# A change to a kernel

A Trainium2 kernel in raw Bass. Each change is traced through the code before it is run; then its result is given, and at the end why.

## The inputs

From the reference program:

~~~python
kernel_name = 'mk_decoder_postln_d1_seqx_r4_f02ba1'
~~~

The reference program's inputs, by name, type and shape:

~~~text
x: float32 [16, 256, 256]
ctx_1024: float32 [16, 256, 256]
itok_BxSx2_0_63: int32 [16, 256, 2]
L0_attn_qkv_weight: float32 [768, 256]
L0_attn_proj_weight: float32 [256, 256]
L0_attn_proj_bias: float32 [256]
L0_xattn_Wq: float32 [256, 256]
L0_xattn_Wk: float32 [256, 256]
L0_xattn_Wv: float32 [256, 256]
L0_xattn_Wo: float32 [256, 256]
L0_xattn_bo: float32 [256]
L0_ffn_U1: float32 [256, 64]
L0_ffn_V1: float32 [64, 1024]
L0_ffn_b1: float32 [1024]
L0_ffn_U2: float32 [1024, 64]
L0_ffn_V2: float32 [64, 256]
L0_ffn_b2: float32 [256]
~~~

## The kernel

This version passes the check below. Parts that the changes do not touch are left out, as marked.

~~~python
from contextlib import ExitStack
import numpy as np
import concourse.bass as bass
from concourse import mybir
F32 = mybir.dt.float32
F32R = mybir.dt.float32r
F16 = mybir.dt.float16
I32 = mybir.dt.int32
U32 = mybir.dt.uint32
ALU = mybir.AluOpType
ACT = mybir.ActivationFunctionType
AX = mybir.AxisListType
P = 128
B, T, C = 16, 256, 256
TT = T // P
CC = C // P
H1, D1 = 32, 8
G1 = P // D1
H2, D2 = 16, 16
PR = 2 * D2
TR = P // 2
SR = PR + D2
NB = 3
HEADS = [8 * c + 2 * e + 4 * s + f for c in range(CC) for e in range(2) for s in range(2) for f in range(2)]
NQ = 8
HC = 4
HP = 32
VW = P + G1
R, F = 64, 1024
FB = 512
NFB = B * T // FB
NF = F // P
SCALE = float(D2) ** -0.5
LN_EPS = 1e-5
DEN_EPS = 1e-15
MAX_UNIT = 256.0
MAX_CLAMP = 1.6e7
MAGIC = 1.5 * 2.0 ** 23
TWO_PI = 2 * np.pi
PI_A = 6.28125
PI_B = float(np.float32(np.float32((TWO_PI - PI_A) * 2 ** 20).round() / 2 ** 20))
PI_C = float(np.float32(TWO_PI - PI_A - PI_B))
HALF_PI = float(np.float32(np.pi / 2))
PI_LOW = 3.1415925
def wait(eng, sem, value):
    if not isinstance(value, int) or value > 0:
        eng.wait_ge(sem, value)
def build(nc, a):
    ctx = ExitStack()
    with ctx:
        def sb(name, shape, dt=F32):
            return ctx.enter_context(nc.sbuf_tensor(name, shape, dt))
        def pb(name, shape, dt=F32):
            return ctx.enter_context(nc.psum_tensor(name, shape, dt))
        def sem(name):
            return ctx.enter_context(nc.semaphore(name))
        def parts(name, shape):
            return sb(name + "_h", shape, F32R), sb(name + "_l", shape, F32R)
# ... lines 59 to 66 left out
        w_d2 = parts("w_d2", [P, C])
        w_u1 = sb("w_u1", [P, CC, 2 * R])
        w_u2 = sb("w_u2", [P, NF, R])
# ... lines 70 to 77 left out
        minus_half = sb("minus_half", [P, TT])
# ... lines 79 to 93 left out
        xs_fm = parts("xs_fm", [P, CC, T])
# ... lines 95 to 100 left out
        lin_tm = sb("lin_tm", [P, TT, C])
# ... lines 102 to 129 left out
        att_raw = sb("att_raw", [P, CC, T])
        y2 = sb("y2", [P, TT, C])
        stage_d2 = y2[:, 0]
        st2 = sb("st2", [P, TT, 6])
        mv2 = sb("mv2", [P, TT, 2])
        ve2 = sb("ve2", [P, TT])
        rs2 = sb("rs2", [P, TT])
        x2_tm = sb("x2_tm", [P, TT, C])
        x2_fm = sb("x2_fm", [P, CC, T])
        p_hi = sb("p_hi", [P, T], F32R)
        gel = early.rearrange("p (g t) -> p g t", t=FB)
        qf_fm = [t[:].rearrange("p c t -> p (c t)") for t in xs_fm]
        x2_blk = x_tm
        y3 = x_fm
        st3 = sb("st3", [P, 2, TT, 6])
        mv3 = sb("mv3", [P, 2, TT, 2])
        ve3 = sb("ve3", [P, 2, TT])
        nm3 = sb("nm3", [P, 2, TT])
        rs3 = sb("rs3", [P, 2, TT])
        y_out = c_fm
        SC = [pb(f"SC{i}", [P, HC, T]) for i in range(2)]
        FR = [pb(f"FR{i}", [P, 512]) for i in range(2)]
        BK = [pb(f"BK{i}", [P, 512]) for i in range(2)]
        s_stage = [sem(f"s_stage{i}") for i in range(10)]
        s_early_const = sem("s_early_const")
        s_w_rest = sem("s_w_rest")
        s_b_p1, s_b_o2, s_b_ff2 = sem("s_b_p1"), sem("s_b_o2"), sem("s_b_ff2")
        s_pos = sem("s_pos")
# ... lines 158 to 167 left out
        s_x2_in = [sem(f"s_x2_in{i}") for i in range(2)]
        s_out = [sem(f"s_out{i}") for i in range(2)]
# ... lines 170 to 176 left out
        s_x1_hi, s_p_hi, s_qf_hi = sem("s_x1_hi"), sem("s_p_hi"), sem("s_qf_hi")
# ... lines 178 to 183 left out
        s_wo_mm, s_x2t_mm, s_p_mm = map(sem, ("s_wo_mm", "s_x2t_mm", "s_p_mm"))
        s_h_mm, s_u2_mm, s_ff_mm = map(sem, ("s_h_mm", "s_u2_mm", "s_ff_mm"))
        s_q1_ev, s_kv1_ev, s_k2_ev, s_v2_ev, s_vk_ev, s_lin_ev = map(
            sem, ("s_q1_ev", "s_kv1_ev", "s_k2_ev", "s_v2_ev", "s_vk_ev", "s_lin_ev"))
        s_lint_ev, s_proj_ev, s_x1t_ev, s_q2_ev = map(sem, ("s_lint_ev", "s_proj_ev", "s_x1t_ev", "s_q2_ev"))
        s_max, s_shift_ev, s_exp = map(sem, ("s_max", "s_shift_ev", "s_exp"))
        s_pvc_ev, s_pvd_ev = sem("s_pvc_ev"), sem("s_pvd_ev")
        s_att_ev, s_attt_ev, s_wo_ev, s_x2t_ev, s_p_ev = map(
            sem, ("s_att_ev", "s_attt_ev", "s_wo_ev", "s_x2t_ev", "s_p_ev"))
        s_gelu, s_qf_ev, s_y3 = map(sem, ("s_gelu", "s_qf_ev", "s_y3"))
        s_q_part, s_k_part = sem("s_q_part"), sem("s_k_part")
        s_q_rot, s_k_rot = sem("s_q_rot"), sem("s_k_rot")
        s_k_rope, s_q_rope = sem("s_k_rope"), sem("s_q_rope")
        s_lin_den = sem("s_lin_den")
        s_shift_part, s_shift = sem("s_shift_part"), sem("s_shift")
        s_rden2 = sem("s_rden2")
        s_st1, s_mv1, s_ve1 = sem("s_st1"), sem("s_mv1"), sem("s_ve1")
        s_st2, s_mv2, s_ve2 = sem("s_st2"), sem("s_mv2"), sem("s_ve2")
        s_st3, s_mv3, s_ve3 = sem("s_st3"), sem("s_mv3"), sem("s_ve3")
        s_rs1, s_rs2, s_rs3 = sem("s_rs1"), sem("s_rs2"), sem("s_rs3")
        s_mr1 = sem("s_mr1")
        s_xb, s_x1, s_x1b, s_x2, s_x2b, s_y = map(sem, ("s_xb", "s_x1", "s_x1b", "s_x2", "s_x2b", "s_y"))
        s_apart = sem("s_apart")
        def wait_apart(eng, sem, value):
            wait(eng, sem, value)
            eng.sem_inc(s_apart, 1)
        N_W_REST = 5
        N_K_DMA, N_Q_DMA = 4, 2
        def on(i):
            return 0 <= i < B
        LAST = B - 1
        S1_GROUPS = (0, 2, 1, 3)
        def flat(ap):
            return ap.rearrange("p a b -> p (a b)")
# ... lines 218 to 223 left out
        N_STAGED = [16, 16, 16, 16, 16, 16, 16, 16, 32, 32]
        KV1, KV1_C1, Q1, K2, V2, P1, Q2, O2, V1, DD2 = range(10)
        N_DVE_LO = 6
        SA, SB = SC
# ... lines 228 to 231 left out
        def _(sp):
            def load_x_fm(m):
                wait(sp, s_xs, m - 1)
                sp.dma_start(x_fm[:, m % 2], a["x_fm"][m]).then_inc(s_x_fm[m % 2], 16)
            def load_x_tm(m):
                wait(sp, s_proj_ev, m - 1)
                sp.dma_start(x_tm[:, m % 2], a["x_tm"][m]).then_inc(s_x_tm[m % 2], 16)
            def load_c(m):
                wait(sp, s_cs, m - 1)
                sp.dma_start(c_fm[:, m % 2], a["c_fm"][m]).then_inc(s_c_fm[m % 2], 16)
            def place_k(n):
                sp.wait_ge(s_k_rope, n + 1)
                wait(sp, s_s2_mm, NQ * (n - 2))
                for e in range(2):
                    for s in range(2):
# ... lines 247 to 251 left out
            def place_q(n):
                sp.wait_ge(s_q_rope, n + 1)
                grp = q_grp[n % NB][:].rearrange("p (c e) t -> p e c t", e=2)
                for s in range(2):
                    src, dst = TR * s + PR, TR * s
                    sp.dma_start(grp[dst:dst + PR, 1], grp[src:src + PR, 0]).then_inc(s_q_placed[n % NB], 16)
            def stage_in(k, dst, name):
                sp.dma_start(dst, a[name]).then_inc(s_stage[k], 16)
# ... lines 260 to 290 left out
            def tables_in(lo, hi, done):
                for i, dst in enumerate((cos_t, sin_t)):
                    sp.dma_start(dst[:, lo:hi], a["rope"][i].rearrange("c h f n -> (c h f) n")[:, lo:hi].unsqueeze(0)
                                 .broadcast_to([8, D2, hi - lo])).then_inc(done, 16)
            def tables_of_pair(k):
                tables_in((2 * k + 2) * T, (2 * k + 4) * T, s_tab_in[k % 2])
            tables_in(0, 2 * T, s_tab_first)
            def keep(q):
                sp.wait_ge(s_x2b, q + 1)
                sp.dma_start(a["x2"][q], x2b[:, q % 2]).then_inc(s_x2_out[q % 2], 16)
# ... lines 301 to 335 left out
            def fetch(i, h):
                sp.dma_start(x2_blk[:, h], a["x2"][bass.ds(2 * i + h, 1)].rearrange("o p t c -> (o p) t c")
                             ).then_inc(s_x2_in[h], 16)
            def ffn_block(i, more=True):
                for h in range(2):
                    if more:
                        sp.wait_ge(s_y3, 2 * i + h + 1)
                        fetch(i + 1, h)
                for h in range(2):
                    sp.wait_ge(s_y, 4 * i + 2 * h + 2)
                    sp.dma_start(a["out"][bass.ds(2 * i + h, 1)].rearrange("o p t c -> (o p) t c"),
                                 y_out[:, h]).then_inc(s_out[h], 16)
            sp.wait_ge(s_proj_ev, B)
            for h in range(2):
                sp.wait_ge(s_x2_out[h], 16)
                fetch(0, h)
            keep(LAST - 1)
            keep(LAST)
            for h in range(2):
# ... lines 355 to 358 left out
            for h in range(2):
                sp.wait_ge(s_out[h], 16 * NFB)
        @block.gpsimd
        def _(pool):
            def split_in(m, src, dst, loaded, used, s_hi, s_lo):
                pool.wait_ge(loaded[m % 2], 16 * (m // 2 + 1))
                for done, count in used:
                    wait(pool, done, count)
                hi, lo, x = flat(dst[0][:]), flat(dst[1][:]), flat(src[:, m % 2])
                pool.tensor_scalar(hi, x, 1.0, 0.0, ALU.mult, ALU.add).then_inc(s_hi, 1)
                pool.wait_ge(s_hi, m + 1)
                pool.tensor_tensor(lo, x, hi.bitcast(F32), ALU.subtract).then_inc(s_lo, 1)
            def split_x(m):
                split_in(m, x_fm, xs_fm, s_x_fm, ((s_kv1_mm, 2 * m), (s_q1_mm, m)), s_x_hi, s_xs)
            def split_c(m):
                split_in(m, c_fm, cs_fm, s_c_fm, ((s_v2_mm, m), (s_k2_mm, m)), s_c_hi, s_cs)
            def residual_bias(m):
                pool.wait_ge(s_x_tm[m % 2], 16 * (m // 2 + 1))
                if m == 0:
                    pool.wait_ge(s_b_p1, 16)
                pool.tensor_tensor(x_tm[:, m % 2], x_tm[:, m % 2], b_p1[:].unsqueeze(1).broadcast_to([P, TT, C]),
                                   ALU.add).then_inc(s_xb, 1)
            def rope_k(n):
                cos, sin = (t[:, n * T:(n + 1) * T].unsqueeze(1).broadcast_to([P, CC, T]) for t in (cos_t, sin_t))
# ... lines 383 to 386 left out
                pool.wait_ge(s_k2_ev, n + 1)
                pool.tensor_tensor(k_cos[:], k16[:], cos, ALU.mult).then_inc(s_k_part, 1)
                pool.wait_ge(s_k_rot, n + 1)
                pool.tensor_tensor(k_sin[:], k_rot[:], sin, ALU.mult).then_inc(s_k_part, 1)
                if n >= 1:
                    for e in range(2):
                        pool.wait_ge(s_k_placed[(n - 1) % NB][e], 16 * N_K_DMA * ((n - 1) // NB + 1))
                pool.wait_ge(s_k_part, 2 * n + 2)
                pool.tensor_tensor(k_rope[:], k_cos[:], k_sin[:], ALU.add).then_inc(s_k_rope, 1)
            def rope_q(n):
                cos, sin = (t[:, n * T:(n + 1) * T].unsqueeze(1).broadcast_to([P, CC, T]) for t in (cos_t, sin_t))
# ... lines 398 to 405 left out
            def att_scale(p):
                pool.wait_ge(s_rden2, p + 1)
                out = flat(lin_tm[:]).rearrange("p (q b u d) -> p q b u d", q=2, b=T // HP, u=2)
                for half in range(2):
                    part = slice(2 * half, 2 * half + 2)
                    pool.tensor_tensor(out[:, :, :, half], o_tok[:, part, :, 0:D2],
                                       rden2[:, part].unsqueeze(3).broadcast_to([P, 2, T // HP, D2]), ALU.mult
                                       ).then_inc(s_att_ev, 1)
            def att_lo(p):
                pool.wait_ge(s_att_hi, p + 1)
                pool.wait_ge(s_att_raw, p + 1)
                pool.tensor_tensor(flat(att_fm[1][:]), flat(att_raw[:]), flat(att_fm[0][:]).bitcast(F32), ALU.subtract
                                   ).then_inc(s_attt_ev, 1)
            def rstd1(n):
                if n == 0:
                    pool.wait_ge(s_half, 1)
                pool.wait_ge(s_ve1, 2 * n + 2)
                pool.tensor_tensor(rs1[:], ve1[:], minus_half[:], ALU.pow).then_inc(s_rs1, 1)
                pool.wait_ge(s_rs1, n + 1)
                pool.tensor_tensor(mr1[:], nm1[:], rs1[:], ALU.mult).then_inc(s_mr1, 1)
            def residual2(n):
                pool.wait_ge(s_x1, 2 * n + 2)
                if n == 0:
                    pool.wait_ge(s_b_o2, 16)
                wait(pool, s_wo_ev, n - 2)
                pool.tensor_tensor(x1b[:, n % NB], x1_tm[:], b_o2[:].unsqueeze(1).broadcast_to([P, TT, C]),
                                   ALU.add).then_inc(s_x1b, 1)
            def norm2(q):
                pool.wait_ge(s_ve2, 2 * q + 2)
                pool.tensor_tensor(rs2[:], ve2[:], minus_half[:], ALU.pow).then_inc(s_rs2, 1)
                pool.wait_ge(s_rs2, q + 1)
                wait(pool, s_x2t_mm, q)
                for t in range(TT):
                    pool.tensor_scalar(x2_tm[:, t], y2[:, t], nm2[:, t:t + 1], rs2[:, t:t + 1],
                                       ALU.add, ALU.mult).then_inc(s_x2, 1)
            def keep_x2(q):
                pool.wait_ge(s_x2, 2 * q + 2)
                if q == 0:
                    pool.wait_ge(s_b_ff2, 16)
                wait(pool, s_x2_out[q % 2], 16 * (q // 2))
                pool.tensor_tensor(x2b[:, q % 2], x2_tm[:],
                                   b_ff2[:].unsqueeze(1).broadcast_to([P, TT, C]), ALU.add).then_inc(s_x2b, 1)
# ... lines 448 to 480 left out
            def weights_lo(k, done):
                pool.wait_ge(s_w_hi, k + 1)
                src, hi, lo = split[k]
                pool.tensor_tensor(lo, src, hi.bitcast(F32), ALU.subtract).then_inc(done, 1)
            split_x(1)
            residual_bias(0)
# ... lines 487 to 514 left out
            def norm3(i):
                for h in range(2):
                    pool.wait_ge(s_ve3, 4 * i + 2 * h + 2)
                    pool.tensor_tensor(rs3[:, h], ve3[:, h], minus_half[:], ALU.pow).then_inc(s_rs3, 1)
                    wait_apart(pool, s_rs3, 2 * i + h + 1)
                    if not isinstance(i, int) or i > 0:
                        wait_apart(pool, s_out[h], 16 * i)
                    for t in range(TT):
                        pool.tensor_scalar(y_out[:, h, t], y3[:, h, t], nm3[:, h, t:t + 1], rs3[:, h, t:t + 1],
                                           ALU.add, ALU.mult).then_inc(s_y, 1)
            norm3(0)
            with pool.Fori(1, NFB) as i:
                norm3(i)
        @block.scalar
        def _(act):
            act.dma_start(freq[:], a["freq"]).then_inc(s_pos, 16)
            act.dma_start(c_fm[:, 0], a["c_fm"][0]).then_inc(s_c_fm[0], 16)
            for k, name in ((K2, "w_k2"), (V2, "w_v2")):
                act.dma_start(split[k][0], a[name]).then_inc(s_stage[k], 16)
            act.dma_start(ident16[:], a["ident16"]).then_inc(s_w_rest, 16)
            act.dma_start(b_p1[:], a["b_p1"].unsqueeze(0).broadcast_to([P, C])).then_inc(s_b_p1, 16)
            def weights_hi(k):
                act.wait_ge(s_stage[k], N_STAGED[k])
                src, hi, _ = split[k]
                act.activation(hi, src, ACT.Copy).then_inc(s_w_hi, 1)
            for k in (KV1, KV1_C1, Q1, K2, V2):
                weights_hi(k)
            act.wait_ge(s_ang, 8)
            act.activation(tab[:, 0], red[:, 1], ACT.Sin).then_inc(s_tab, 1)
            act.activation(tab[:, 1], red[:, 0], ACT.Sin).then_inc(s_tab, 1)
            act.activation(tab[:, 2], red[:, 0], ACT.Sin, scale=-1.0).then_inc(s_tab, 1)
            act.wait_ge(s_ones, 1)
            def ev_q1(m):
                act.wait_ge(s_q1_mm, m + 1)
                act.activation(q1_fm[:].rearrange("p c t -> p (c t)"), BK[0][:], ACT.Relu).then_inc(s_q1_ev, 1)
            def ev_kv1(m, t, src):
                act.wait_ge(s_kv1_mm, 2 * m + t + 1)
                act.activation(kv1_tm[:, t, :, 0:P], src[:].rearrange("p (c e) -> p c e", e=P),
                               ACT.Relu).then_inc(s_kv1_ev, 1)
            def ev_v2(n, src=BK[0]):
                if n == 0:
                    act.wait_ge(s_v_ones, NB)
                act.wait_ge(s_v2_mm, n + 1)
                act.activation(v_aug[n % NB][:, :, :, 0:D2],
                               src[:].rearrange("p (t h d) -> p t h d", t=TT, h=H2),
                               ACT.Copy).then_inc(s_v2_ev, 1)
            def ev_k2(n, src=FR[0]):
                act.wait_ge(s_k2_mm, n + 1)
                wait(act, s_k_rope, n)
                act.activation(flat(k16[:]), src[:], ACT.Copy).then_inc(s_k2_ev, 1)
            def ev_q2(n, src=FR[0]):
                act.wait_ge(s_q2_mm, n + 1)
                wait(act, s_q_rope, n)
                act.activation(flat(q16[:]), src[:], ACT.Copy).then_inc(s_q2_ev, 1)
            def ev_shift(b):
                act.wait_ge(s_shift_mm, b + 1)
                act.activation(q_grp[b % NB][TR + PR:P], shift_t16[TR + PR:P].unsqueeze(1).broadcast_to([PR, HC, T]),
                               ACT.Copy).then_inc(s_shift_ev, 1)
            def ev_lint(m, src=FR[0]):
                act.wait_ge(s_lint_mm, m + 1)
                act.activation(flat(lin_fm[0][:]), src[:], ACT.Copy).then_inc(s_lin_hi, 1)
            def norm1(n):
                act.wait_ge(s_mr1, n + 1)
                wait(act, s_x1b, n)
                for t in range(TT):
                    act.activation(x1_tm[:, t], y1[:, t], ACT.Identity, bias=mr1[:, t:t + 1],
                                   scale=rs1[:, t:t + 1]).then_inc(s_x1, 1)
            def ev_att(p):
                act.wait_ge(s_att_raw, p + 1)
                wait(act, s_wo_mm, p)
                act.activation(flat(att_fm[0][:]), flat(att_raw[:]), ACT.Copy).then_inc(s_att_hi, 1)
            def ev_x1(n, src=FR[0]):
                act.wait_ge(s_x1t_mm, n + 1)
                act.activation(flat(x1_fm[0][:]), src[:], ACT.Copy).then_inc(s_x1_hi, 1)
            def ev_x2t(q):
                act.wait_ge(s_x2t_mm, q + 1)
                act.activation(x2_fm[:].rearrange("p c t -> p (c t)"), FR[1][:], ACT.Copy).then_inc(s_x2t_ev, 1)
            def ev_p(q):
                act.wait_ge(s_p_mm, q + 1)
                wait(act, s_p_ev, q)
                act.activation(p_hi[R:P], FR[1][R:P, 0:T], ACT.Copy).then_inc(s_p_hi, 1)
                act.activation(p_fm[0:R, q * T:(q + 1) * T], FR[1][0:R, 0:T], ACT.Copy).then_inc(s_p_hi, 1)
# ... lines 597 to 693 left out
            act.preload_act_table(ACT.Gelu_apprx_tanh)
            act.sem_inc(s_gelu, 4)
            def gelu(i, f):
                if not isinstance(i, int) or i > 0:
                    act.wait_ge(s_u2_mm, NF * i - NF + f + 1)
                act.wait_ge(s_h_mm, NF * i + f + 1)
                act.activation(gel[:, f], SC[f % 4 // 2][:].rearrange("p h t -> p (h t)")[
                    :, FB * (f % 2):FB * (f % 2) + FB], ACT.Gelu_apprx_tanh,
                    bias=b_ff1[:, f:f + 1]).then_inc(s_gelu, 1)
            def ev_qf(i):
                act.wait_ge(s_u2_mm, NF * i + NF)
                act.activation(qf_fm[0][:], FR[0][:], ACT.Copy).then_inc(s_qf_hi, 1)
            act.wait_ge(s_pv_mm, NQ * B - 2)
            for f in range(4):
                gelu(0, f)
            act.wait_ge(s_pv_mm, NQ * B)
            gelu(0, 4)
            ev_att(LAST)
            for f in range(5, NF):
                gelu(0, f)
            ev_x2t(LAST - 1)
            ev_p(LAST - 1)
            for f in range(4):
                gelu(1, f)
            ev_qf(0)
            for f in range(4, NF):
                gelu(1, f)
            ev_x2t(LAST)
            ev_p(LAST)
            with act.Fori(2, NFB) as i:
                for f in range(4):
                    gelu(i, f)
                ev_qf(i - 1)
                for f in range(4, NF):
                    gelu(i, f)
            ev_qf(NFB - 1)
        @block.vector
        def _(dve):
            dve.memset(shift16[:].bitcast(F32), 0.0).then_inc(s_zeros, 1)
            for i in range(NB):
                dve.memset(q_grp[i][:].bitcast(F32), 0.0).then_inc(s_q_zeros, 1)
            dve.wait_ge(s_pos, 16 * 3)
            dve.tensor_copy(ang[:], pos[:]).then_inc(s_ang, 1)
            dve.wait_ge(s_ang, 1)
            dve.tensor_scalar(ang[:], ang[:], freq[:, 0:1], None, ALU.mult).then_inc(s_ang, 1)
            dve.wait_ge(s_ang, 2)
            for k, quarter in enumerate((0.0, 0.25)):
                ins = dve.tensor_scalar(turns[:, k], ang[:], 1.0 / TWO_PI, quarter, ALU.mult, ALU.add)
            ins.then_inc(s_ang, 1)
            dve.wait_ge(s_ang, 3)
            dve.tensor_scalar(turns[:], turns[:], MAGIC, -MAGIC, ALU.add, ALU.add).then_inc(s_ang, 1)
            dve.wait_ge(s_ang, 4)
            dve.scalar_tensor_tensor(red[:], turns[:], -PI_A, ang[:].unsqueeze(1).broadcast_to([P, 2, T]),
                                     ALU.mult, ALU.add).then_inc(s_ang, 1)
            dve.wait_ge(s_ang, 5)
            dve.scalar_tensor_tensor(red[:], turns[:], -PI_B, red[:], ALU.mult, ALU.add).then_inc(s_ang, 1)
            def weights_lo(k):
                dve.wait_ge(s_w_hi, k + 1)
                src, hi, lo = split[k]
                dve.tensor_tensor(lo, src, hi.bitcast(F32), ALU.subtract).then_inc(s_w_lo, 1)
            weights_lo(KV1)
            dve.wait_ge(s_ang, 6)
            dve.scalar_tensor_tensor(red[:], turns[:], -PI_C, red[:], ALU.mult, ALU.add).then_inc(s_ang, 1)
            weights_lo(KV1_C1)
            dve.wait_ge(s_ang, 7)
            dve.tensor_scalar(red[:, 0], red[:, 0], PI_LOW, -PI_LOW, ALU.min, ALU.max)
            dve.tensor_scalar(red[:, 1], red[:, 1], HALF_PI, None, ALU.add).then_inc(s_red, 1)
            dve.wait_ge(s_red, 1)
            dve.tensor_scalar(red[:, 1], red[:, 1], PI_LOW, -PI_LOW, ALU.min, ALU.max).then_inc(s_ang, 1)
# ... lines 763 to 766 left out
            def vk(n, src=FR[1]):
                dve.wait_ge(s_vk_mm, n + 1)
                dve.tensor_tensor(vk_sb[:], src[:, 0:CC * VW].rearrange("p (c e) -> p c e", c=CC),
                                  vk_mask[:].unsqueeze(1).broadcast_to([P, CC, VW]), ALU.mult).then_inc(s_vk_ev, 1)
            def lin(n, src=FR):
                den = [src[t][:, 0:CC * VW].rearrange("p (c e) -> p c e", c=CC) for t in range(TT)]
                for t in range(TT):
                    dve.wait_ge(s_lin_mm, 2 * n + t + 1)
                    dve.tensor_scalar(den1[:, t], den[t][:, :, P:VW], DEN_EPS, None, ALU.add).then_inc(s_lin_den, 1)
                dve.wait_ge(s_lin_den, 3 * n + 2)
                dve.reciprocal(rden1[:], den1[:]).then_inc(s_lin_den, 1)
# ... lines 778 to 785 left out
            def turn_halves(dst, src, s_rot):
                dve.stream_shuffle(dst[:].bitcast(U32), src[:].bitcast(U32), [i ^ (D2 // 4) for i in range(32)]
                                   ).then_inc(s_rot, 1)
            def k_halves(n):
                dve.wait_ge(s_k2_ev, n + 1)
                turn_halves(k_rot, k16, s_k_rot)
# ... lines 792 to 799 left out
            def q_halves(n):
                dve.wait_ge(s_q2_ev, n + 1)
                turn_halves(rot, q16, s_q_rot)
# ... lines 803 to 810 left out
            def rope_q_sum(n):
                wait(dve, s_s2_mm, NQ * (n - 2))
                dve.wait_ge(s_q_part, 2 * n + 2)
                dve.tensor_tensor(q_grp[n % NB][:].rearrange("p (c e) t -> p e c t", e=2)[:, 0], q_cos[:], q_sin[:],
                                  ALU.add).then_inc(s_q_rope, 1)
            def lint(n, src=FR[0]):
                dve.wait_ge(s_lin_hi, n + 1)
                dve.tensor_tensor(flat(lin_fm[1][:]), src[:], flat(lin_fm[0][:]).bitcast(F32), ALU.subtract
                                  ).then_inc(s_lint_ev, 1)
            def add1(n, src=FR[1]):
                dve.wait_ge(s_proj_mm, n + 1)
                dve.wait_ge(s_xb, n + 1)
                wait(dve, s_x1, 2 * n)
                dve.tensor_tensor(y1[:], src[:].rearrange("p (t c) -> p t c", t=TT), x_tm[:, n % 2], ALU.add
                                  ).then_inc(s_proj_ev, 1)
            def stats(y, ready, st, s_st, mv, s_mv, base):
                dve.wait_ge(*ready)
                for t in range(TT):
                    dve.bn_stats(st[:, t], y[:, t]).then_inc(s_st, 1)
                for t in range(TT):
                    wait_apart(dve, s_st, base + t + 1)
                    dve.bn_aggr(mv[:, t], st[:, t]).then_inc(s_mv, 1)
                dve.wait_ge(s_mv, base + TT)
            def stats1(n):
                stats(y1, (s_proj_ev, n + 1), st1, s_st1, mv1, s_mv1, 2 * n)
                dve.tensor_scalar(ve1[:], mv1[:, :, 1], LN_EPS, None, ALU.add).then_inc(s_ve1, 1)
                dve.tensor_scalar(nm1[:], mv1[:, :, 0], -1.0, None, ALU.mult).then_inc(s_ve1, 1)
            def ev_x1(n, src=FR[0]):
                dve.wait_ge(s_x1_hi, n + 1)
                dve.tensor_tensor(flat(x1_fm[1][:]), src[:], flat(x1_fm[0][:]).bitcast(F32), ALU.subtract
                                  ).then_inc(s_x1t_ev, 1)
            def ev_p(p):
                dve.wait_ge(s_p_hi, 2 * p + 2)
                dve.tensor_tensor(p_fm[R:P, p * T:(p + 1) * T], FR[1][R:P, 0:T], p_hi[R:P].bitcast(F32),
                                  ALU.subtract).then_inc(s_p_ev, 1)
            def row_max(b, c, src=SA):
                t, q = c % TT, S1_GROUPS[c // TT]
                dve.wait_ge(s_s1_mm, NQ * b + c + 1)
                dve.tensor_reduce(nmax[:, t, :, 2 * q:2 * q + 2], src[:].rearrange("p (s f) t -> p s f t", s=2),
                                  AX.X, ALU.max, negate=True).then_inc(s_max, 1)
# ... lines 851 to 860 left out
            def ev_shift(b):
                dve.wait_ge(s_shift_mm, b + 1)
                dve.tensor_copy(q_grp[b % NB][PR:2 * PR], shift_t16[PR:2 * PR].unsqueeze(1).broadcast_to([PR, HC, T])
                                ).then_inc(s_shift_ev, 1)
            def turn_pv(b, half):
                dve.wait_ge(s_pv_mm, NQ * b + NQ // 2 * (half + 1))
                dve.transpose(o_tok[:, 2 * half:2 * half + 2].rearrange("p q b r -> p (q b r)"), BK[half][:]
                              ).then_inc((s_pvc_ev, s_pvd_ev)[half], 1)
            def att_norm(p):
                dve.wait_ge(s_pvc_ev, p + 1)
                dve.wait_ge(s_pvd_ev, p + 1)
                dve.reciprocal(rden2[:], o_tok[:, :, :, D2]).then_inc(s_rden2, 1)
            def att_turn(p):
                dve.wait_ge(s_att_ev, 2 * p + 2)
                wait(dve, s_attt_ev, p)
                dve.transpose(flat(att_raw[:]), flat(lin_tm[:])).then_inc(s_att_raw, 1)
            def add2(p, src=BK[1]):
                dve.wait_ge(s_wo_mm, p + 1)
                dve.wait_ge(s_x1b, p + 1)
                wait(dve, s_x2, 2 * p)
                dve.tensor_tensor(y2[:], src[:].rearrange("p (t c) -> p t c", t=TT), x1b[:, p % NB], ALU.add
                                  ).then_inc(s_wo_ev, 1)
            def stats2(p):
                stats(y2, (s_wo_ev, p + 1), st2, s_st2, mv2, s_mv2, 2 * p)
                dve.tensor_scalar(ve2[:], mv2[:, :, 1], LN_EPS, None, ALU.add).then_inc(s_ve2, 1)
                dve.tensor_scalar(nm2[:], mv2[:, :, 0], -1.0, None, ALU.mult).then_inc(s_ve2, 1)
# ... lines 887 to 977 left out
            turn_pv(LAST, 0)
            add2(LAST - 1, FR[0])
            turn_pv(LAST, 1)
            att_norm(LAST)
            stats2(LAST - 1)
            att_turn(LAST)
            ev_p(LAST - 1)
            add2(LAST)
            stats2(LAST)
            def ffn_block(i):
                dve.wait_ge(s_qf_hi, i + 1)
                dve.tensor_tensor(qf_fm[1][:], FR[0][:], qf_fm[0][:].bitcast(F32), ALU.subtract
                                  ).then_inc(s_qf_ev, 1)
                for h in range(2):
                    dve.wait_ge(s_ff_mm, 2 * i + h + 1)
                    dve.wait_ge(s_x2_in[h], 16 * (i + 1))
                    if not isinstance(i, int) or i > 0:
                        dve.wait_ge(s_y, 4 * i - 2 + 2 * h)
                    dve.tensor_tensor(y3[:, h], BK[h][:].rearrange("p (t c) -> p t c", t=TT), x2_blk[:, h], ALU.add
                                      ).then_inc(s_y3, 1)
                for h in range(2):
                    stats(y3[:, h], (s_y3, 2 * i + h + 1), st3[:, h], s_st3, mv3[:, h], s_mv3, 4 * i + 2 * h)
                    dve.tensor_scalar(ve3[:, h], mv3[:, h, :, 1], LN_EPS, None, ALU.add).then_inc(s_ve3, 1)
                    dve.tensor_scalar(nm3[:, h], mv3[:, h, :, 0], -1.0, None, ALU.mult).then_inc(s_ve3, 1)
            ffn_block(0)
            ev_p(LAST)
            with dve.Fori(1, NFB) as i:
                ffn_block(i)
        @block.tensor
        def _(pe):
            def product(out, lhs, rhs, chunks=range(CC)):
                for c in chunks:
                    for k, (i, j) in enumerate(((0, 0), (0, 1), (1, 0))):
                        mm = pe.matmul(out, lhs(i, c), rhs(j, c), start=(c + k == 0), stop=(c + k == CC + 1))
                return mm
            def feature_major(out, w, col, x):
                for o in range(CC):
                    mm = product(out[:, o * T:(o + 1) * T],
                                 lambda i, c: w[i][:, c, col + o * P:col + (o + 1) * P], lambda i, c: x[i][:, c])
                return mm
            def q1(m):
                if m >= 3:
                    pe.wait_ge(s_v2_ev, m - 1)
                feature_major(BK[0], w_q1, 0, xs_fm).then_inc(s_q1_mm, 1)
            def kv1(m, t, out):
                if t == 0:
                    pe.wait_ge(s_xs, m + 1)
                    if m >= 3:
                        pe.wait_ge(s_proj_ev, m)
                product(out[:], lambda i, c: xs_fm[i][:, c, t * P:(t + 1) * P],
                        lambda i, c: w_kv1[i][:, c]).then_inc(s_kv1_mm, 1)
# ... lines 1029 to 1037 left out
            def project(dst, src, w, t):
                return product(dst[:, t * C:(t + 1) * C], lambda i, c: src[i][:, c, t * P:(t + 1) * P],
                               lambda i, c: w[i][:, c])
            def k2(n, out=FR[0]):
                pe.wait_ge(s_cs, n + 1)
                if on(n + 1) and n >= 2:
                    pe.wait_ge(s_kv1_ev, 2 * (n + 1) + 2)
                feature_major(out, w_k2, 0, cs_fm).then_inc(s_k2_mm, 1)
            def v2(n, out=BK[0]):
                if n >= 2:
                    pe.wait_ge(s_pvc_ev, n - 1)
                for t in range(TT):
                    mm = project(out, cs_fm, w_v2, t)
                mm.then_inc(s_v2_mm, 1)
            def vk(m, out=FR[1]):
                pe.wait_ge(s_kv1_ev, 2 * m + 2)
                for c in range(CC):
                    for t in range(TT):
                        mm = pe.matmul(out[:, c * VW:(c + 1) * VW], kv1_tm[:, t, c, 0:P], kv1_tm[:, t, CC + c],
                                       start=(t == 0), stop=(t == TT - 1))
                mm.then_inc(s_vk_mm, 1)
# ... lines 1059 to 1070 left out
            def turn(dst, src, done):
                for c in range(CC):
                    for t in range(TT):
                        mm = pe.transpose(dst[:, c * T + t * P:c * T + (t + 1) * P], src[:, t, c * P:(c + 1) * P],
                                          ident[:])
                mm.then_inc(done, 1)
            def lin_t(m, out=FR[0]):
                pe.wait_ge(s_lin_ev, 2 * m + 2)
                turn(out, lin_tm, s_lint_mm)
            def proj1(m, out=FR[1]):
                pe.wait_ge(s_lint_ev, m + 1)
                for t in range(TT):
                    mm = project(out, lin_fm, w_p1, t)
                mm.then_inc(s_proj_mm, 1)
            def x1_t(n, out=FR[0]):
                pe.wait_ge(s_x1, 2 * n + 2)
                if n >= 2:
                    pe.wait_ge(s_k2_ev, n + 1)
                turn(out, x1_tm, s_x1t_mm)
            def q2(n, out=FR[0]):
                pe.wait_ge(s_x1t_ev, n + 1)
                feature_major(out, w_q2, 0, x1_fm).then_inc(s_q2_mm, 1)
# ... lines 1093 to 1155 left out
            def wo(p, out=BK[1]):
                if p == 0:
                    pe.wait_ge(s_qo_lo, 2)
                pe.wait_ge(s_attt_ev, p + 1)
                for t in range(TT):
                    mm = project(out, att_fm, w_o2, t)
                mm.then_inc(s_wo_mm, 1)
            def x2_t(q):
                pe.wait_ge(s_x2, 2 * q + 2)
                if on(q + 5):
                    pe.wait_ge(s_vk_ev, q + 6)
                elif q + 5 == B:
                    pe.wait_ge(s_proj_ev, B)
                else:
                    pe.wait_ge(s_p_ev, q)
                turn(FR[1], x2_tm, s_x2t_mm)
            def p_ff(q):
                pe.wait_ge(s_x2t_ev, q + 1)
                for c in range(CC):
                    mm = pe.matmul(FR[1][:, 0:T], w_u1[:, c], x2_fm[:, c], start=(c == 0), stop=(c == CC - 1))
                mm.then_inc(s_p_mm, 1)
# ... lines 1177 to 1330 left out
            def h_ff(i, f):
                wait_apart(pe, s_gelu, NF * i + f + 1)
                out = SC[f % 4 // 2][:].rearrange("p h t -> p (h t)")[:, FB * (f % 2):FB * (f % 2) + FB]
                for k in range(2):
                    mm = pe.matmul(out, w_v1[k][:, f * P:(f + 1) * P], p_fm[:, bass.ds(i * FB, FB)],
                                   start=(k == 0), stop=(k == 1))
                mm.then_inc(s_h_mm, 1)
            def h_ff4(i, half):
                for f in range(4 * half, 4 * half + 4):
                    h_ff(i, f)
            def u2_ff4(i, half):
                if half == 0 and isinstance(i, int) and i == 0:
                    pe.wait_ge(s_wo_ev, LAST)
                elif half == 0:
                    pe.wait_ge(s_qf_ev, i)
                for f in range(4 * half, 4 * half + 4):
                    wait_apart(pe, s_gelu, NF * i + f + 5)
                    pe.matmul(FR[0][R * (f % 2):R * (f % 2) + R, :], w_u2[:, f], gel[:, f],
                              start=(f < 2), stop=(f >= NF - 2)).then_inc(s_u2_mm, 1)
            def v2_ff(i):
                pe.wait_ge(s_qf_ev, i + 1)
                for h in range(2):
                    if not isinstance(i, int) or i > 0:
                        pe.wait_ge(s_y3, 2 * i + h - 1)
                    else:
                        pe.wait_ge((s_pvc_ev, s_wo_ev)[h], B)
                    for t in range(TT):
                        tok = slice((2 * h + t) * P, (2 * h + t + 1) * P)
                        for k, (a_, b_) in enumerate(((0, 0), (0, 1), (1, 0))):
                            mm = pe.matmul(BK[h][:, t * C:(t + 1) * C], qf_fm[a_][:, tok], w_d2[b_][:],
                                           start=(k == 0), stop=(k == 2))
                    mm.then_inc(s_ff_mm, 1)
            def ffn_block(i):
                pe.wait_ge(s_p_ev, 2 * i + 2)
                h_ff4(i, 0)
                u2_ff4(i - 1, 1)
                h_ff4(i, 1)
                v2_ff(i - 1)
                u2_ff4(i, 0)
            pe.wait_ge(s_p_ev, 2)
            pe.wait_ge(s_exp, NQ * B - 1)
            h_ff(0, 0)
            h_ff(0, 1)
            pv(LAST, 6)
            pv(LAST, 7)
            h_ff(0, 2)
            h_ff(0, 3)
            h_ff4(0, 1)
            x2_t(LAST - 1)
            u2_ff4(0, 0)
            p_ff(LAST - 1)
            wo(LAST)
            pe.wait_ge(s_p_ev, 4)
            h_ff4(1, 0)
            u2_ff4(0, 1)
            h_ff4(1, 1)
            v2_ff(0)
            x2_t(LAST)
            u2_ff4(1, 0)
            p_ff(LAST)
            with pe.Fori(2, NFB) as i:
                ffn_block(i)
            u2_ff4(NFB - 1, 1)
            v2_ff(NFB - 1)
def kernel(**inputs):
    import concourse.bacc as bacc
    from concourse.bass_utils import run_bass_kernel_spmd
    def chunks(w):
        return np.ascontiguousarray(w.reshape(-1, P, w.shape[1]).transpose(1, 0, 2))
    get = {k: np.asarray(v) for k, v in inputs.items()}
    x, c = get["x"], get["ctx_1024"]
    rows, heads = np.arange(P), np.arange(G1)
    vk_mask = np.concatenate([rows[:, None] // D1 == rows[None] // D1, rows[:, None] // D1 == heads[None]], 1)
    shift_rows = np.zeros((PR, NQ, T), np.float16)
    for i in range(NQ):
        shift_rows[D2 + i, i] = MAX_UNIT
        shift_rows[D2 + NQ + i, i] = 1.0
    by_group = [D2 * h + d for h in HEADS for d in range(D2)]
    by_turned = [D2 * HEADS[HC * (2 * half + q) + k] + d
                 for q in range(2) for k in range(HC) for half in range(2) for d in range(D2)]
    inv_freq = np.float32(1.0) / np.float32(100.0) ** (np.arange(0, 8, 2, dtype=np.float32) / np.float32(8))
    arrays = {
        "x_fm": x.reshape(B, T, CC, P).transpose(0, 3, 2, 1),
        "c_fm": c.reshape(B, T, CC, P).transpose(0, 3, 2, 1),
        "x_tm": x.reshape(B, TT, P, C).transpose(0, 2, 1, 3),
        "pos": get["itok_BxSx2_0_63"].transpose(2, 0, 1),
        "w_kv1": chunks(get["L0_attn_qkv_weight"].T[:, C:]).reshape(P, -1),
        "w_q1": chunks(get["L0_attn_qkv_weight"].T[:, :C]).reshape(P, -1),
        "w_p1": chunks(get["L0_attn_proj_weight"].T).reshape(P, -1),
        "w_q2": chunks(get["L0_xattn_Wq"].T).reshape(P, -1),
        "w_k2": chunks(get["L0_xattn_Wk"].T).reshape(P, -1),
        "w_v2": chunks(get["L0_xattn_Wv"].T[:, by_group]).reshape(P, -1),
        "w_o2": chunks(get["L0_xattn_Wo"].T[by_turned]).reshape(P, -1),
        "w_u1": chunks(get["L0_ffn_U1"]),
        "w_v1": get["L0_ffn_V1"],
        "w_u2": chunks(get["L0_ffn_U2"]),
        "w_d2": get["L0_ffn_V2"],
        "b_ff1": get["L0_ffn_b1"].reshape(NF, P).T,
        "b_p1": get["L0_attn_proj_bias"],
        "b_o2": get["L0_xattn_bo"],
        "b_ff2": get["L0_ffn_b2"],
        "ident": np.eye(P, dtype=np.float32),
        "ident16": np.eye(P, dtype=np.float16),
        "vk_mask": vk_mask.astype(np.float32),
        "shift_rows": shift_rows.reshape(PR, -1),
        "freq": np.tile(np.repeat(inv_freq, B), 2).reshape(P, 1).astype(np.float32),
    }
    arrays = {k: np.ascontiguousarray(v) for k, v in arrays.items()}
    nc = bacc.Bacc("TRN2", target_bir_lowering=False, num_devices=1)
    aps = {k: nc.dram_tensor(f"in_{k}", v.shape, mybir.dt.from_np(v.dtype), kind="ExternalInput").ap()
           for k, v in arrays.items()}
    aps["rope"] = nc.dram_tensor("rope_tables", (2, 2, 2, 4, B * T), F16, kind="Internal").ap()
    aps["x2"] = nc.dram_tensor("x2_kept", (B, P, TT, C), F32, kind="Internal").ap()
    aps["out"] = nc.dram_tensor("out_0", (B, P, TT, C), F32, kind="ExternalOutput").ap()
    build(nc, aps)
    r = run_bass_kernel_spmd(nc, [{f"in_{k}": v for k, v in arrays.items()}], core_ids=[0])
    out = r.results[0]["out_0"]
    return np.ascontiguousarray(out.transpose(0, 2, 1, 3)).reshape(B, T, C)
~~~

## The check

Each version is built for the chip and then run in the instruction-level simulator with its race detector on. The run must end, and the outputs must be finite and agree with the reference within bounds. A version can fail by a data race, a semaphore race, a deadlock, NaN or inf, wrong values, a read of memory that it has not written, or a refusal by the build. The simulator fills memory that was never written with NaN and refuses most reads of bytes that still belong to an earlier tile.

## Change 1, to the kernel above

~~~diff
--- before.py
+++ after.py
@@ -138,13 +138,16 @@
         x2_fm = sb("x2_fm", [P, CC, T])
         p_hi = sb("p_hi", [P, T], F32R)
         gel = early.rearrange("p (g t) -> p g t", t=FB)
-        qf_fm = [t[:].rearrange("p c t -> p (c t)") for t in xs_fm]
+        qf_fm = xs_fm[0][:].rearrange("p c t -> p (c t)")
+        q_sum = att_raw[0:R].rearrange("p c t -> p (c t)")
+        q_up = lin_tm[0:R].rearrange("p t c -> p (t c)")
         x2_blk = x_tm
         y3 = x_fm
         st3 = sb("st3", [P, 2, TT, 6])
         mv3 = sb("mv3", [P, 2, TT, 2])
         ve3 = sb("ve3", [P, 2, TT])
         nm3 = sb("nm3", [P, 2, TT])
+        mr3 = sb("mr3", [P, 2, TT])
         rs3 = sb("rs3", [P, 2, TT])
         y_out = c_fm
         SC = [pb(f"SC{i}", [P, HC, T]) for i in range(2)]
@@ -190,7 +193,7 @@
         s_pvc_ev, s_pvd_ev = sem("s_pvc_ev"), sem("s_pvd_ev")
         s_att_ev, s_attt_ev, s_wo_ev, s_x2t_ev, s_p_ev = map(
             sem, ("s_att_ev", "s_attt_ev", "s_wo_ev", "s_x2t_ev", "s_p_ev"))
-        s_gelu, s_qf_ev, s_y3 = map(sem, ("s_gelu", "s_qf_ev", "s_y3"))
+        s_gelu, s_q_up, s_q_sum, s_qf_ev, s_y3 = map(sem, ("s_gelu", "s_q_up", "s_q_sum", "s_qf_ev", "s_y3"))
         s_q_part, s_k_part = sem("s_q_part"), sem("s_k_part")
         s_q_rot, s_k_rot = sem("s_q_rot"), sem("s_k_rot")
         s_k_rope, s_q_rope = sem("s_k_rope"), sem("s_q_rope")
@@ -201,7 +204,7 @@
         s_st2, s_mv2, s_ve2 = sem("s_st2"), sem("s_mv2"), sem("s_ve2")
         s_st3, s_mv3, s_ve3 = sem("s_st3"), sem("s_mv3"), sem("s_ve3")
         s_rs1, s_rs2, s_rs3 = sem("s_rs1"), sem("s_rs2"), sem("s_rs3")
-        s_mr1 = sem("s_mr1")
+        s_mr1, s_mr3, s_y_act = sem("s_mr1"), sem("s_mr3"), sem("s_y_act")
         s_xb, s_x1, s_x1b, s_x2, s_x2b, s_y = map(sem, ("s_xb", "s_x1", "s_x1b", "s_x2", "s_x2b", "s_y"))
         s_apart = sem("s_apart")
         def wait_apart(eng, sem, value):
@@ -342,7 +345,11 @@
                         sp.wait_ge(s_y3, 2 * i + h + 1)
                         fetch(i + 1, h)
                 for h in range(2):
-                    sp.wait_ge(s_y, 4 * i + 2 * h + 2)
+                    if more:
+                        sp.wait_ge(s_y, 4 * i + 2 * h + 2)
+                    else:
+                        sp.wait_ge(s_y_act, 2 + h)
+                        sp.wait_ge(s_y, 4 * i + h)
                     sp.dma_start(a["out"][bass.ds(2 * i + h, 1)].rearrange("o p t c -> (o p) t c"),
                                  y_out[:, h]).then_inc(s_out[h], 16)
             sp.wait_ge(s_proj_ev, B)
@@ -523,8 +530,17 @@
                         pool.tensor_scalar(y_out[:, h, t], y3[:, h, t], nm3[:, h, t:t + 1], rs3[:, h, t:t + 1],
                                            ALU.add, ALU.mult).then_inc(s_y, 1)
             norm3(0)
-            with pool.Fori(1, NFB) as i:
+            with pool.Fori(1, NFB - 1) as i:
                 norm3(i)
+            i = NFB - 1
+            for h in range(2):
+                pool.wait_ge(s_ve3, 4 * i + 2 * h + 2)
+                pool.tensor_tensor(rs3[:, h], ve3[:, h], minus_half[:], ALU.pow).then_inc(s_rs3, 1)
+                pool.wait_ge(s_rs3, 2 * i + h + 1)
+                pool.tensor_tensor(mr3[:, h], nm3[:, h], rs3[:, h], ALU.mult).then_inc(s_mr3, 1)
+            pool.wait_ge(s_out[1], 16 * i)
+            pool.tensor_scalar(y_out[:, 1, 0], y3[:, 1, 0], nm3[:, 1, 0:1], rs3[:, 1, 0:1],
+                               ALU.add, ALU.mult).then_inc(s_y, 1)
         @block.scalar
         def _(act):
             act.dma_start(freq[:], a["freq"]).then_inc(s_pos, 16)
@@ -700,9 +716,15 @@
                 act.activation(gel[:, f], SC[f % 4 // 2][:].rearrange("p h t -> p (h t)")[
                     :, FB * (f % 2):FB * (f % 2) + FB], ACT.Gelu_apprx_tanh,
                     bias=b_ff1[:, f:f + 1]).then_inc(s_gelu, 1)
-            def ev_qf(i):
-                act.wait_ge(s_u2_mm, NF * i + NF)
-                act.activation(qf_fm[0][:], FR[0][:], ACT.Copy).then_inc(s_qf_hi, 1)
+            def ev_up(i, cols=slice(0, FB), last=0):
+                act.wait_ge(s_u2_mm, NF * i + NF + NF * last)
+                if not isinstance(i, int) or i + last > 0:
+                    act.wait_ge(s_q_sum, i + last)
+                act.activation(q_up[:, cols], FR[last][R:P, 0:cols.stop - cols.start], ACT.Copy).then_inc(s_q_up, 1)
+            def ev_qf(i, cols=slice(0, FB)):
+                wait(act, s_ff_mm, 2 * i)
+                act.wait_ge(s_q_sum, i + 1)
+                act.activation(qf_fm[0:R, cols], q_sum[:, cols], ACT.Copy).then_inc(s_qf_hi, 1)
             act.wait_ge(s_pv_mm, NQ * B - 2)
             for f in range(4):
                 gelu(0, f)
@@ -715,18 +737,42 @@
             ev_p(LAST - 1)
             for f in range(4):
                 gelu(1, f)
+            ev_up(0)
+            gelu(1, 4)
+            gelu(1, 5)
             ev_qf(0)
-            for f in range(4, NF):
-                gelu(1, f)
+            gelu(1, 6)
+            gelu(1, 7)
             ev_x2t(LAST)
             ev_p(LAST)
-            with act.Fori(2, NFB) as i:
+            with act.Fori(2, NFB - 1) as i:
                 for f in range(4):
                     gelu(i, f)
+                ev_up(i - 1)
+                gelu(i, 4)
+                gelu(i, 5)
                 ev_qf(i - 1)
-                for f in range(4, NF):
-                    gelu(i, f)
-            ev_qf(NFB - 1)
+                gelu(i, 6)
+                gelu(i, 7)
+            i = NFB - 1
+            for f in range(4):
+                gelu(i, f)
+            ev_up(i - 1)
+            gelu(i, 4)
+            ev_qf(i - 1)
+            for f in range(5, NF):
+                gelu(i, f)
+            ev_up(i, slice(0, T))
+            ev_qf(i, slice(0, T))
+            ev_up(i, slice(T, FB), last=1)
+            act.wait_ge(s_q_sum, NFB + 1)
+            act.activation(qf_fm[0:R, T:FB], q_sum[:, T:FB], ACT.Copy).then_inc(s_qf_hi, 1)
+            for h, rows in enumerate((range(TT), (1,))):
+                act.wait_ge(s_mr3, h + 1)
+                act.wait_ge(s_out[h], 16 * (NFB - 1))
+                for t in rows:
+                    act.activation(y_out[:, h, t], y3[:, h, t], ACT.Identity, bias=mr3[:, h, t:t + 1],
+                                   scale=rs3[:, h, t:t + 1]).then_inc(s_y_act, 1)
         @block.vector
         def _(dve):
             dve.memset(shift16[:].bitcast(F32), 0.0).then_inc(s_zeros, 1)
@@ -984,25 +1030,53 @@
             ev_p(LAST - 1)
             add2(LAST)
             stats2(LAST)
+            def sum_q(i, cols=slice(0, FB), last=0):
+                wait_apart(dve, s_q_up, i + 1 + last)
+                if not isinstance(i, int) or i > 0:
+                    wait_apart(dve, s_qf_hi, i)
+                dve.tensor_tensor(q_sum[:, cols], FR[last][0:R, 0:cols.stop - cols.start], q_up[:, cols], ALU.add).then_inc(s_q_sum, 1)
+            def ev_qf(i, cols=slice(0, FB), last=0):
+                dve.wait_ge(s_q_sum, i + 1 + last)
+                dve.wait_ge(s_qf_hi, i + 1 + last)
+                dve.tensor_tensor(qf_fm[R:P, cols], q_sum[:, cols], qf_fm[0:R, cols].bitcast(F32), ALU.subtract
+                                  ).then_inc(s_qf_ev, 1)
+            def add3(i, h):
+                dve.wait_ge(s_ff_mm, 2 * i + h + 1)
+                dve.wait_ge(s_x2_in[h], 16 * (i + 1))
+                if not isinstance(i, int) or i > 0:
+                    dve.wait_ge(s_y, 4 * i - 2 + 2 * h)
+                dve.tensor_tensor(y3[:, h], BK[h][:].rearrange("p (t c) -> p t c", t=TT), x2_blk[:, h], ALU.add
+                                  ).then_inc(s_y3, 1)
+            def stats3(i, h):
+                stats(y3[:, h], (s_y3, 2 * i + h + 1), st3[:, h], s_st3, mv3[:, h], s_mv3, 4 * i + 2 * h)
+                dve.tensor_scalar(ve3[:, h], mv3[:, h, :, 1], LN_EPS, None, ALU.add).then_inc(s_ve3, 1)
+                dve.tensor_scalar(nm3[:, h], mv3[:, h, :, 0], -1.0, None, ALU.mult).then_inc(s_ve3, 1)
             def ffn_block(i):
-                dve.wait_ge(s_qf_hi, i + 1)
-                dve.tensor_tensor(qf_fm[1][:], FR[0][:], qf_fm[0][:].bitcast(F32), ALU.subtract
-                                  ).then_inc(s_qf_ev, 1)
-                for h in range(2):
-                    dve.wait_ge(s_ff_mm, 2 * i + h + 1)
-                    dve.wait_ge(s_x2_in[h], 16 * (i + 1))
-                    if not isinstance(i, int) or i > 0:
-                        dve.wait_ge(s_y, 4 * i - 2 + 2 * h)
-                    dve.tensor_tensor(y3[:, h], BK[h][:].rearrange("p (t c) -> p t c", t=TT), x2_blk[:, h], ALU.add
-                                      ).then_inc(s_y3, 1)
-                for h in range(2):
-                    stats(y3[:, h], (s_y3, 2 * i + h + 1), st3[:, h], s_st3, mv3[:, h], s_mv3, 4 * i + 2 * h)
-                    dve.tensor_scalar(ve3[:, h], mv3[:, h, :, 1], LN_EPS, None, ALU.add).then_inc(s_ve3, 1)
-                    dve.tensor_scalar(nm3[:, h], mv3[:, h, :, 0], -1.0, None, ALU.mult).then_inc(s_ve3, 1)
+                sum_q(i)
+                ev_qf(i)
+                add3(i, 0)
+                add3(i, 1)
+                stats3(i, 0)
+                stats3(i, 1)
+            dve.wait_ge(s_attt_ev, B)
             ffn_block(0)
             ev_p(LAST)
-            with dve.Fori(1, NFB) as i:
+            with dve.Fori(1, NFB - 2) as i:
                 ffn_block(i)
+            sum_q(NFB - 2)
+            ev_qf(NFB - 2)
+            add3(NFB - 2, 0)
+            add3(NFB - 2, 1)
+            stats3(NFB - 2, 0)
+            sum_q(NFB - 1, slice(0, T))
+            ev_qf(NFB - 1, slice(0, T))
+            stats3(NFB - 2, 1)
+            sum_q(NFB - 1, slice(T, FB), last=1)
+            ev_qf(NFB - 1, slice(T, FB), last=1)
+            add3(NFB - 1, 0)
+            add3(NFB - 1, 1)
+            stats3(NFB - 1, 0)
+            stats3(NFB - 1, 1)
         @block.tensor
         def _(pe):
             def product(out, lhs, rhs, chunks=range(CC)):
@@ -1342,31 +1416,43 @@
                 if half == 0 and isinstance(i, int) and i == 0:
                     pe.wait_ge(s_wo_ev, LAST)
                 elif half == 0:
-                    pe.wait_ge(s_qf_ev, i)
+                    pe.wait_ge(s_q_sum, i)
                 for f in range(4 * half, 4 * half + 4):
                     wait_apart(pe, s_gelu, NF * i + f + 5)
                     pe.matmul(FR[0][R * (f % 2):R * (f % 2) + R, :], w_u2[:, f], gel[:, f],
                               start=(f < 2), stop=(f >= NF - 2)).then_inc(s_u2_mm, 1)
+            def u2_half(h):
+                i = NFB - 1
+                if h == 0:
+                    pe.wait_ge(s_q_sum, i)
+                else:
+                    pe.wait_ge(s_p_ev, B)
+                for f in range(NF):
+                    pe.wait_ge(s_gelu, NF * i + f + 5)
+                    pe.matmul(FR[h][R * (f % 2):R * (f % 2) + R, 0:T], w_u2[:, f], gel[:, f, h * T:(h + 1) * T],
+                              start=(f < 2), stop=(f >= NF - 2)).then_inc(s_u2_mm, 1)
+            def v2_half(i, h):
+                if not isinstance(i, int) or i > 0:
+                    pe.wait_ge(s_y3, 2 * i + h - 1)
+                else:
+                    pe.wait_ge((s_pvc_ev, s_wo_ev)[h], B)
+                for t in range(TT):
+                    tok = slice((2 * h + t) * P, (2 * h + t + 1) * P)
+                    for k in range(2):
+                        mm = pe.matmul(BK[h][:, t * C:(t + 1) * C], qf_fm[:, tok], w_d2[k][:],
+                                       start=(k == 0), stop=(k == 1))
+                mm.then_inc(s_ff_mm, 1)
             def v2_ff(i):
                 pe.wait_ge(s_qf_ev, i + 1)
                 for h in range(2):
-                    if not isinstance(i, int) or i > 0:
-                        pe.wait_ge(s_y3, 2 * i + h - 1)
-                    else:
-                        pe.wait_ge((s_pvc_ev, s_wo_ev)[h], B)
-                    for t in range(TT):
-                        tok = slice((2 * h + t) * P, (2 * h + t + 1) * P)
-                        for k, (a_, b_) in enumerate(((0, 0), (0, 1), (1, 0))):
-                            mm = pe.matmul(BK[h][:, t * C:(t + 1) * C], qf_fm[a_][:, tok], w_d2[b_][:],
-                                           start=(k == 0), stop=(k == 2))
-                    mm.then_inc(s_ff_mm, 1)
+                    v2_half(i, h)
             def ffn_block(i):
                 pe.wait_ge(s_p_ev, 2 * i + 2)
                 h_ff4(i, 0)
                 u2_ff4(i - 1, 1)
                 h_ff4(i, 1)
+                u2_ff4(i, 0)
                 v2_ff(i - 1)
-                u2_ff4(i, 0)
             pe.wait_ge(s_p_ev, 2)
             pe.wait_ge(s_exp, NQ * B - 1)
             h_ff(0, 0)
@@ -1384,14 +1470,22 @@
             h_ff4(1, 0)
             u2_ff4(0, 1)
             h_ff4(1, 1)
-            v2_ff(0)
             x2_t(LAST)
             u2_ff4(1, 0)
+            v2_ff(0)
             p_ff(LAST)
-            with pe.Fori(2, NFB) as i:
+            with pe.Fori(2, NFB - 1) as i:
                 ffn_block(i)
-            u2_ff4(NFB - 1, 1)
-            v2_ff(NFB - 1)
+            pe.wait_ge(s_p_ev, B)
+            h_ff4(NFB - 1, 0)
+            u2_ff4(NFB - 2, 1)
+            h_ff4(NFB - 1, 1)
+            v2_ff(NFB - 2)
+            u2_half(0)
+            u2_half(1)
+            for h in range(2):
+                pe.wait_ge(s_qf_ev, NFB + h)
+                v2_half(NFB - 1, h)
 def kernel(**inputs):
     import concourse.bacc as bacc
     from concourse.bass_utils import run_bass_kernel_spmd
~~~

### Trace

1. Hunks in order.
- Buffers: `qf_fm` becomes `xs_fm[0]` only. `q_sum` takes `att_raw[0:R]` and `q_up` takes `lin_tm[0:R]`. `mr3` is new, 16 bytes per partition.
- Semaphores: `s_q_up`, `s_q_sum`, `s_mr3` and `s_y_act` are new.
- SP: the last block waits on `s_y_act` and `s_y`.
- Pool: the loop stops before block 7, and the tail writes `rs3`, `mr3` and `y_out[:, 1, 0]`.
- ACT: `ev_up` and a new `ev_qf` appear, block 7 is peeled, and ACT writes three slices of `y_out`.
- DVE: `sum_q`, `ev_qf`, `add3` and `stats3` replace the block body, with blocks 6 and 7 peeled.
- PE: `u2_half` and `v2_half` are new. `u2_ff4(i, 0)` moves before `v2_ff(i - 1)`, and block 7 is peeled.

2. Arithmetic. Even f accumulates in `FR[0]` rows 0 to 63 and odd f in rows 64 to 127. The old code multiplied all 128 rows by `w_d2`. That needs the 64 rows of `L0_ffn_V2` in both halves, and `N_STAGED` of 32 for `DD2` fits two staging DMAs. The new code adds the halves, puts hi in rows 0:64 and the remainder in 64:128, and multiplies by `w_d2[0]` and `w_d2[1]`. The result is (hi+lo)(Wh+Wl), so one more term than before is kept. The values agree.

3. Operand legality. `ev_up` reads PSUM partitions 64:128 and writes SBUF 0:64. `sum_q` has one PSUM input, `FR[last][0:R]`, within the limit of one PSUM tensor input that the Trainium skill's PSUM page gives for VectorE. DVE `ev_qf` has two SBUF inputs, both starting at partition 0, so the differing-quadrant hang of the skill's VectorE page does not arise; its output starts at 64. `qf_fm` is F32R, written by ACT and DVE outputs and read as F32 through a bitcast, as the old `qf_fm` was. `q_sum[:, cols]` is [64, 512] or [64, 256], matching its partners.

4. Do the aliases hit live data? `lin_tm` is last read by DVE `att_turn(LAST)`, which increments `s_att_raw`. ACT's `ev_att(LAST)` waits `s_att_raw` 16 before `ev_up(0)`. `att_raw` is last read by ACT `ev_att(LAST)` and Pool `att_lo(LAST)`. Pool waits `s_att_hi` 16 and then raises `s_attt_ev`; DVE has `dve.wait_ge(s_attt_ev, B)` before `sum_q(0)`. Both close. `xs_fm[0]` was overwritten at the same stage before.

5. Steady reuse, block i.
- `q_up`: `ev_up(i)` waits `s_q_sum` i, so `sum_q(i-1)` has read it.
- `q_sum`: `sum_q(i)` waits `s_qf_hi` i, so ACT has read it. DVE's own read in `ev_qf(i-1)` is followed by `s_qf_ev`, then PE, then `s_ff_mm`, which `add3(i-1, 0)` waits for.
- `qf_fm[0:R]`: ACT waits `s_ff_mm` 2i, meaning `v2_ff(i-1)` is finished, and that had waited for DVE's `s_qf_ev`. `qf_fm[R:P]`: DVE waits `s_qf_hi` i+1, which is later still.
- `FR[0]`: `u2_ff4(i, 0)` waits `s_q_sum` i. That sum waited for `s_q_up` i, so both readers are past the bank. ACT and DVE do not read it together, since `sum_q` waits for `ev_up`.

6. Does moving `u2_ff4(i, 0)` earlier create a cycle? At i=1, PE runs `h_ff4(1,0)`, `u2_ff4(0,1)` (`s_u2_mm` 8), `h_ff4(1,1)`, `x2_t(LAST)`, `u2_ff4(1,0)`. The last waits `s_q_sum` 1, which needs `ev_up(0)`; ACT issues that after `gelu(1,3)`, whose inputs are ready. `v2_ff(0)` needs `s_qf_ev` 1 from DVE `ev_qf(0)`, which waits for ACT `ev_qf(0)`, placed after `gelu(1,5)`, whose h product is already issued. Its BK waits are `s_pvc_ev` 16 and `s_wo_ev` 16, both preceding `sum_q(0)` on DVE. `p_ff(LAST)` needs `ev_x2t(LAST)`, which follows `gelu(1,7)`. DVE's `ev_p(LAST)` follows `ffn_block(0)`, which needs only `s_ff_mm` 2 and the fetched x2. At i=4, `u2_ff4(4,0)` needs `sum_q(3)`, DVE first finishes block 2, and `v2_ff(2)` sits in the previous PE block. ACT `ev_qf(3)` waits `s_ff_mm` 6, from that same block. No cycle.

7. Block 7 counts. Loops give PE and ACT 2 to 6, DVE 1 to 5, Pool 1 to 6. PE issues `v2_ff(6)` before `u2_half(0)`; it waits `s_qf_ev` 7, fed by `ev_up(6)`, `sum_q(6)` and ACT `ev_qf(6)` (`s_ff_mm` 12, `s_q_sum` 7). All stand after `gelu(7,4)` at the latest. `u2_half(0)` waits `s_q_sum` 7 and gelu 56+f+5; the final value is 68, equal to 4+64. It brings `s_u2_mm` to 64, and `u2_half(1)` to 72. `ev_up(7)` waits 64 and `s_q_sum` 7; with `last=1` it waits 72 and `s_q_sum` 8. `sum_q` waits `s_q_up` 8 and 9, and ACT makes exactly 9.

8. Could the two column halves collide? In block 7 the second `sum_q` writes columns 256:512. Old data there was released by `s_qf_hi` 7. The second half lives in `FR[1]`, where `pe.wait_ge(s_p_ev, B)` covers DVE's last read and, through `s_p_hi` 32, ACT's. `ev_up(..., last=1)` reads `FR[1][R:P, 0:T]`, the columns written. ACT's final `qf_fm` write is at T:FB, disjoint from `v2_half(7,0)`, and `v2_ff(6)` is covered by `s_ff_mm` 14. PE waits `s_qf_ev` 8, then 9; for BK it waits `s_y3` 13 and 14. Closed.

9. DVE tail. Order is stats3(6,0), sum and split A, stats3(6,1), sum and split B. Stats bases are 24, 26, 28 and 30 in program order, matching the single DVE producer. `add3(7,0)` waits `s_y` 26 and `add3(7,1)` waits 28; Pool's blocks 0 to 6 give 28. The Pool tail is not needed for these, so no loop of waits.

10. Normalised output. Pool waits `s_ve3` 30 and 32 of 32, writes `rs3` (`s_rs3` 15, 16), waits for it, then writes `mr3`. ACT computes rs·y − mean·rs, equal to the old (y − mean)·rs. ACT waits `s_mr3` h+1, which transitively covers `rs3` and `y3`, and `s_out[h]` 112, which frees `y_out`. Pool writes `[1,0]` after `s_out[1]` 112; ACT writes `[0,0]`, `[0,1]`, `[1,1]`. Every slice has a writer.

11. SP's end. For h=0 it waits `s_y_act` 2 and `s_y` 28; for h=1, 3 and 29. Pool adds exactly one increment after 28. Each semaphore has one incrementing engine, so no wait can be met by another's increment. The calls of SP `ffn_block` are left out; the printed `more` flag names the last block, since it suppresses `fetch(i + 1, h)`.

12. Activation table: the skill's ScalarE page says cheap functions such as copy and identity are in every set, so Identity after Gelu stays valid. Space grows by 16 bytes and four semaphores; the total cannot be formed.

13. Weighing. No fault was met. The riskiest new access is `sum_q(0)` writing over `att_raw`, closed by `dve.wait_ge(s_attt_ev, B)`. Next is `u2_half(1)` in `FR[1]`, closed by `pe.wait_ge(s_p_ev, B)`. The forecast is a pass, with residual doubt in the left-out SP lines and builder limits.

Verdict before the run: it passes the check (chance of passing: 88 in 100).

### Result

The version passed the check. It also gave the right result on a Trainium2 chip.

## Why change 1 passed

A near version failed with a semaphore race:

~~~text
SemaphoreRace: SP (I-489) waits for semaphore $239 s_y >= 30, which can be met by Activation (I-2478) (incremented it to 29), Activation (I-2479) (incremented it to 30) and also by Activation (I-2478) (incremented it to 29), Pool (I-1367) (incremented it to 31): on hardware the wait may pass after either.
~~~

From that version to this one:

~~~diff
--- before.py
+++ after.py
@@ -205,5 +205,5 @@
         s_st3, s_mv3, s_ve3 = sem("s_st3"), sem("s_mv3"), sem("s_ve3")
         s_rs1, s_rs2, s_rs3 = sem("s_rs1"), sem("s_rs2"), sem("s_rs3")
-        s_mr1, s_mr3 = sem("s_mr1"), sem("s_mr3")
+        s_mr1, s_mr3, s_y_act = sem("s_mr1"), sem("s_mr3"), sem("s_y_act")
         s_xb, s_x1, s_x1b, s_x2, s_x2b, s_y = map(sem, ("s_xb", "s_x1", "s_x1b", "s_x2", "s_x2b", "s_y"))
         s_apart = sem("s_apart")
@@ -346,5 +346,9 @@
                         fetch(i + 1, h)
                 for h in range(2):
-                    sp.wait_ge(s_y, 4 * i + 2 * h + 2)
+                    if more:
+                        sp.wait_ge(s_y, 4 * i + 2 * h + 2)
+                    else:
+                        sp.wait_ge(s_y_act, 2 + h)
+                        sp.wait_ge(s_y, 4 * i + h)
                     sp.dma_start(a["out"][bass.ds(2 * i + h, 1)].rearrange("o p t c -> (o p) t c"),
                                  y_out[:, h]).then_inc(s_out[h], 16)
@@ -769,5 +773,5 @@
                 for t in rows:
                     act.activation(y_out[:, h, t], y3[:, h, t], ACT.Identity, bias=mr3[:, h, t:t + 1],
-                                   scale=rs3[:, h, t:t + 1]).then_inc(s_y, 1)
+                                   scale=rs3[:, h, t:t + 1]).then_inc(s_y_act, 1)
         @block.vector
         def _(dve):
~~~

The easiest place to break was the last block's output, where normalisation is split. ACT writes `y_out[:, 0, 0]`, `y_out[:, 0, 1]` and `y_out[:, 1, 1]`; Pool writes `y_out[:, 1, 0]`. No line orders Pool's write against ACT's.

In the near version both engines incremented `s_y`. After blocks 0 to 6 it stood at 4 × 7 = 28, and SP waited for 30 before storing half 0. The message says the wait can be met by ACT I-2478 and I-2479, or by I-2478 and Pool I-1367. I-1367 is likely the single `pool.tensor_scalar` on `y_out[:, 1, 0]`. In the second case SP could store half 0 before ACT has written `y_out[:, 0, 1]`. The message shows the fault: an increment that the wait does not count but that can stand in for one that it counts must be ordered after the wait or after the increments that it counts, and Pool's is ordered after neither.

Here ACT counts in `s_y_act` and Pool in `s_y`. For the last block SP uses `sp.wait_ge(s_y_act, 2 + h)` and `sp.wait_ge(s_y, 4 * i + h)`: 2 and 28 for half 0, 3 and 29 for half 1. Each count has one incrementing engine working in order, so each value names definite writes. DVE's waits in `add3(NFB - 1, h)`, 26 and 28, are also met by Pool alone.

The trace in hindsight. The forecast was right. Step 11 decided it: it recounts 2 and 28, then 3 and 29, and names the single incrementing engine, which is what the near version lacked. Step 13 ranks `sum_q(0)` over `att_raw` as riskiest instead.

Step 6 is false where it says `ffn_block(0)` "needs only `s_ff_mm` 2 and the fetched x2": it also waits for `s_q_up` 1 and `s_qf_hi` 1 from ACT. Both come before `gelu(1, 6)`, so there is still no cycle.

Step 4 closed `xs_fm[0]` with "was overwritten at the same stage before", not with a wait. Step 11 inferred the left-out SP calls from `more`, and step 12 left the space total open; the pass settles both for the check.

To carry over. When the last writes of a buffer are divided between two engines, check that the consumer's wait counts each engine's increments in its own semaphore, or that every increment it does not count but that can stand in for one that it counts is ordered after the wait or after the increments that it counts, and recount each threshold from the increments that it counts.
